# A change to a kernel

A Trainium2 kernel in raw Bass for eight cores. Each change is traced through the code before it is run; then its result is given, and at the end why.

## The inputs

The reference program's inputs, by name, type and shape, before any split over the cores:

~~~text
L0_attn_x: float32 [8, 512, 128]
L0_attn_Wq: float32 [128, 1024]
L0_attn_Wk: float32 [128, 1024]
L0_attn_Wv: float32 [128, 1024]
L0_attn_Wo: float32 [1024, 128]
L0_attn_rel_emb: float32 [32, 16]
L0_ffn_gate_w: float32 [2, 128]
L0_ffn_w1: float32 [2, 128, 512]
L0_ffn_b1: float32 [2, 512]
L0_ffn_w2: float32 [2, 512, 128]
L0_ffn_b2: float32 [2, 128]
L0_ffn_sw1: float32 [128, 512]
L0_ffn_sb1: float32 [512]
L0_ffn_sw2: float32 [512, 128]
L0_ffn_sb2: float32 [128]
L0_c: float32 [8, 128]
L0_wmod: float32 [128, 768]
~~~

## The kernel

This version passes the check below. Parts that the changes do not touch are left out, as marked.

~~~python
from contextlib import ExitStack
import numpy as np
import concourse.bass as bass
from concourse import mybir
F32 = mybir.dt.float32
F16 = mybir.dt.float16
BF16 = mybir.dt.bfloat16
ALU = mybir.AluOpType
ACT = mybir.ActivationFunctionType
AXX = mybir.AxisListType.X
CORES = 8
P = 128
S, D = 512, 128
H, DK = 16, 64
TPB = S // P
PAIRS = H // 2
# ... lines 17 to 22 left out
FAR = 91
BAND = 2 * FAR + P - 2
# ... lines 25 to 27 left out
K_HI, Q_HI, K_LO, Q_LO = range(4)
# ... lines 29 to 40 left out
WQ, WK, WV, WO = 0, P, 2 * P, 3 * P
W1 = PAIRS * PAIR_COLS
W2 = W1 + EXPERTS * HID
WCOLS = W2 + EXPERTS * HC * D
# ... lines 45 to 64 stand in the diff
    first = P * kt - FAR + 1
    q0, q1 = max(0, first), min(S, first + BAND)
    return q0, q1, q0 - first
# ... lines 68 to 94 left out
def adaln_program(nc, ins, consts, out):
# ... lines 96 to 100 left out
    with ctx:
# ... lines 102 to 104 left out
        def sem(name):
            return ctx.enter_context(nc.semaphore(name))
        twin = [ctx.enter_context(nc.psum_tensor(f"twin{i}", [P, 2 * S], F32)) for i in range(4)]
        bank = [twin[i // 2][:, i % 2 * S:i % 2 * S + S] for i in range(8)]
# ... lines 109 to 114 left out
        wqk_hi = sb("wqk_hi", [P, PAIRS * 2 * P], F16)
        w2_hi = sb("w2_hi", [P, WCOLS - W2], F16)
        w_lo = sb("w_lo", [P, WCOLS], F16)
        exp_bias = sb("exp_bias", [P, 1 + H * BAND])
# ... lines 119 to 124 left out
        probs = sb("probs", [P, 2 * TPB * S])
# ... lines 126 to 153 left out
        gate_diag = sb("gate_diag", [P, P])
# ... lines 155 to 159 left out
        ones = sb("ones", [P, P])
# ... lines 161 to 169 left out
        hid, hid_lo, xm = probs[:, 0:4 * S], probs_lo[:, 0:4 * S], probs_lo[:, 4 * S:8 * S]
        moe_T = sb("moe_T", [P, S])
        (tables_in, buckets_in, x_in, wmod_in, wmod_rest_in, indicator_in, keyrows_in, max_keys_in, bias_out, far_out,
         far_in, stored) = map(sem, ("tables_in", "buckets_in", "x_in", "wmod_in", "wmod_rest_in", "indicator_in",
                                     "keyrows_in", "max_keys_in", "bias_out", "far_out", "far_in", "stored"))
        spread_a = [sem("spread_a0"), sem("spread_a1")]
        spread_b = [sem("spread_b0"), sem("spread_b1")]
        first_spread = sem("first_spread")
        bias_in = [sem(f"bias_in{k}") for k in range(PAIRS)]
        w_in = [sem(f"w_in{k}") for k in range(PAIRS)]
        first_vo_in = sem("first_vo_in")
        ffn_in = [sem("ffn_in0"), sem("ffn_in1")]
        mrow_in = sem("mrow_in")
        first_topT_done, first_mrow_done, first_mrow_in = map(sem, ("first_topT_done", "first_mrow_done", "first_mrow_in"))
        exp_loaded, silu, mod_mm, mod_out, mod_ready = map(
            sem, ("exp_loaded", "silu", "mod_mm", "mod_out", "mod_ready"))
        rel_step, rel_turned, rel_mm, far_mm, bias_row = map(sem, ("rel_step", "rel_turned", "rel_mm", "far_mm", "bias_row"))
        far_step = sem("far_step")
        gates_ready, ffn_ready, gate_diff, gate_cast = sem("gates_ready"), sem("ffn_ready"), sem("gate_diff"), sem("gate_cast")
# ... lines 189 to 195 stand in the diff
              for ph in range(2)]
        (proj_done, scores_done, tops_done, top_done, topT_done, mrow_done, qkv_hi, qkv_lo, exp_done, band_done,
         lo_dve, lo_pool, pv_done, recip_done, norm_done, ctxT_done, ctx_out, wo_done) = map(
            sem, ("proj_done", "scores_done", "tops_done", "top_done", "topT_done", "mrow_done", "qkv_hi",
                  "qkv_lo", "exp_done", "band_done", "lo_dve", "lo_pool", "pv_done", "recip_done",
                  "norm_done", "ctxT_done", "ctx_out", "wo_done"))
        diag_done, spread_gate, wo_ready = sem("diag_done"), sem("spread_gate"), sem("wo_ready")
        ctx_right, attn_out, resid, x_kept = sem("ctx_right"), sem("attn_out"), sem("resid"), sem("x_kept")
        (gate_done, masked, up_done, hid_done, hid_lo_done, down_done, moe_done, moe_back, y_done) = map(
            sem, ("gate_done", "masked", "up_done", "hid_done", "hid_lo_done", "down_done", "moe_done", "moe_back",
                  "y_done"))
        block = ctx.enter_context(nc.Block())
        def st_bank(kt):
# ... lines 209 to 215 stand in the diff
            return s_twin(n, t)[:, hh * S:hh * S + S]
        def pv_bank(n, hh):
            return PROJ if n >= PAIRS - 2 and hh == 0 else PV
        CTX_BANKS = (TURN, PROJ)
        RESID_BANKS = (bank[3], bank[2])
        GATE_BANK, MOE_BANK = WOUT, PV
        UP_BANKS = (bank[0], bank[1], TURN)
        MOE_BACK = (PROJ, TURN)
        LN_BANKS = ((bank[0], bank[1]), (PROJ, TURN))
        LEFT, RIGHT = HALVES = slice(0, S // 2), slice(S // 2, S)
        LAST = PAIRS - 1
# ... lines 227 to 235 left out
        PROJECTIONS = FIRST_PROJECTIONS + [(n, k) for n in range(PAIRS) for k in range(3)
                                           if (n, k) not in FIRST_PROJECTIONS]
        COPIES = dict(zip(POOL_PARTS, (xn,)))
        def nth(n, k):
            return PROJECTIONS.index((n, k)) + 1
        def lo_part_done(n, k):
            for some, semaphore in ((ACT_PARTS, qkv_lo_act), (POOL_PARTS, qkv_lo_pool)):
                if (n, k) in some:
                    return semaphore, some.index((n, k)) + 1
            return qkv_lo, sum(p not in ACT_PARTS + POOL_PARTS for p in PROJECTIONS[:nth(n, k)])
        def projection_read(n, k):
            semaphore, count = lo_part_done(n, k)
            return (proj_copied if (n, k) in POOL_PARTS else semaphore), count
# ... lines 249 to 268 left out
        def biases_in(queue, n):
# ... lines 270 to 272 left out
            queue.dma_start(exp_bias[:, cols].rearrange("p (h c) -> p h c", h=2), toeplitz).then_inc(bias_in[n], 16)
# ... lines 274 to 276 left out
        def _(sp):
# ... lines 278 to 303 left out
            def spread_a_hi(n, h, signal):
                o, first = cols_a(n, h), part(n, K_HI).start
                sp.dma_start(op_a[0:DK, o:o + 2 * S], parts[h * DK:h * DK + DK, first:first + 2 * S]).then_inc(signal, 16)
            def spread_a_lo(n, h, signal):
                o, first = cols_a(n, h), part(n, K_HI).start
# ... lines 309 to 311 left out
            def spread_b_parts(n, h, signal):
                o, first = cols_b(n, h), part(n, Q_HI).start
                sp.dma_start(op_b[0:DK, o:o + 2 * S], parts[h * DK:h * DK + DK, first:first + 2 * S]).then_inc(signal, 16)
            def spread(n):
# ... lines 316 to 318 left out
                sp.wait_ge(*lo_part_done(n, 0))
                for h in range(2):
                    spread_a_lo(n, h, spread_a[n % 2])
                sp.wait_ge(*lo_part_done(n, 1))
# ... lines 323 to 332 left out
            sp.wait_ge(*lo_part_done(0, 0))
# ... lines 334 to 337 left out
            sp.wait_ge(*lo_part_done(0, 1))
# ... lines 339 to 361 left out
            for half in range(2):
                tiles = slice(half * TPB // 2, (half + 1) * TPB // 2)
                sp.wait_ge(y_done, half + 1)
                sp.dma_start(out_d[:, tiles, :], x[:, HALVES[half]].rearrange("p (t d) -> p t d", d=D)).then_inc(stored, 16)
            sp.wait_ge(stored, 32)
        @block.gpsimd
        def _(pool):
            def inverse_std(ph):
                pool.wait_ge(halves, 1)
                for half in range(2):
                    tiles = slice(2 * half, 2 * half + 2)
                    pool.wait_ge(ln[ph]["eps"], half + 1)
                    pool.tensor_tensor(rstd[:, tiles], var_eps[:, tiles], minus_half[:, tiles],
                                       ALU.pow).then_inc(ln[ph]["rstd"], 1)
            def pair_weights_lo(n, first=0, end=PAIR_COLS):
                if first == 0:
                    pool.wait_ge(wqk_hi_done, n + 1)
                    o = n * PAIR_COLS
                    mm = pool.tensor_tensor(w_lo[:, o:o + WV], w_raw[:, o:o + WV], qk_hi(n, 0, 2), ALU.subtract)
                if end > WV:
                    pool.wait_ge(*pair_loaded(n, WV))
                    o = n * PAIR_COLS + WV
                    mm = pool.tensor_tensor(w_lo[:, o:o + P], w_raw[:, o:o + P], w_top(o), ALU.subtract)
                mm.then_inc(w_lo_pool, 1)
            def far_constants():
                both, lo, rows = far[:, 0:2], far[:, 2:4], far[:, 4:6]
# ... lines 388 to 390 left out
                pool.tensor_tensor(lo, both, far_hi[:, :], ALU.subtract).then_inc(far_step, 1)
                pool.tensor_scalar(rows, far_hi[:, :], part_hi, None, ALU.mult)
                pool.wait_ge(far_step, 4)
                pool.tensor_scalar(both, lo, part_lo, None, ALU.mult).then_inc(far_step, 1)
                pool.wait_ge(far_step, 5)
                pool.tensor_tensor(rows, both, rows, ALU.add).then_inc(far_step, 1)
            def lo_part(n, k):
                pool.wait_ge(proj_copied, POOL_PARTS.index((n, k)) + 1)
# ... lines 399 to 409 left out
            pool.memset(ones[:, :], 1.0)
            inverse_std(0)
            pair_weights_lo(0, 0, WV)
            pool.wait_ge(tables_in, 16)
            far_constants()
            pair_weights_lo(0, WV)
# ... lines 416 to 433 stand in the diff
                                       ALU.subtract).then_inc(lo_pool, 1)
            def ffn_weights_lo(k):
                block = FFN_ORDER[k]
                o = W1 + block * PAIR_COLS
                cols = slice(o, o + PAIR_COLS)
                if o < W2:
                    pool.wait_ge(ffn_in[0], 16)
                    top = w_top(o, PAIR_COLS)
                else:
                    pool.wait_ge(ffn_hi_done, k // 2 + 1)
                    top = w2_hi[:, o - W2:o - W2 + PAIR_COLS]
                pool.tensor_tensor(w_lo[:, cols], w_raw[:, cols], top, ALU.subtract).then_inc(ffn_lo_done, 1)
# ... lines 446 to 450 left out
            def expert_constants():
                pool.wait_ge(gate_cast, 2)
                pool.tensor_tensor(gate_lo[:, :], gate32[:, :], gate_hi[:, :], ALU.subtract)
                pool.wait_ge(gates_ready, 1)
                pool.tensor_scalar(b2g[:, :], gates[:, 1:2], b2_sum[:, 1:2], None, ALU.mult).then_inc(ffn_ready, 1)
# ... lines 456 to 469 stand in the diff
                ffn_weights_lo(k)
        @block.scalar
        def _(act):
# ... lines 473 to 475 left out
            act.activation(cT[:, 2:3], minus_half[:, 0:1], ACT.Exp).then_inc(exp_loaded, 1)
            act.wait_ge(tables_in, 16)
            act.activation(cT[:, 1:2], tables[:, T_C:T_C + 1], ACT.Exp, scale=-1.0).then_inc(silu, 1)
# ... lines 479 to 483 left out
            def ffn_weights_hi(k):
                o = (FFN_ORDER[2 * k + 1] - FFN_BLOCKS // 2) * PAIR_COLS
# ... lines 486 to 488 left out
            def modulate_hi(ph, shift, scale):
                s = ln[ph]
                for half, psum in enumerate(LN_BANKS[ph]):
# ... lines 492 to 499 left out
            def exponentials(n, hh, kts):
                for kt in kts:
                    if kt == 0 and n > 0:
                        act.wait_ge(pv_done, 2 * n - 1 + hh)
                        act.wait_ge(lo_dve, lo_count(dve_lo_tiles, n - 1, hh))
# ... lines 505 to 511 stand in the diff
            def v_hi_part(n):
                act.wait_ge(proj_done, nth(n, 2))
                o = (n % RING) * 2 * TPB * VP
                act.activation(v_hi[:, o:o + 2 * TPB * VP].rearrange("p (a c) -> p a c", c=VP)[:, :, 0:DK],
                               proj_bank(n, 2)[:, :].rearrange("p (a c) -> p a c", c=DK), ACT.Copy).then_inc(qkv_hi, 1)
            def lo_part(n, k):
                act.wait_ge(rest_done, ACT_PARTS.index((n, k)) + 1)
# ... lines 519 to 526 left out
            def max_rows_out(n):
# ... lines 528 to 530 left out
                act.activation(max_row[:, :], TURN[0:2 * TPB, 0:P], ACT.Copy, scale=-1.0 / M_SCALE).then_inc(mrow_done, 1)
            def context_out(n):
                act.wait_ge(ctxT_done, n + 1)
                act.activation(ctxT[:, :], TURN[:, :], ACT.Copy).then_inc(ctx_out, 1)
# ... lines 535 to 537 left out
            act.activation(eb_row[:, :], WOUT[0:H, 0:OFFS], ACT.Exp).then_inc(bias_row, 1)
# ... lines 539 to 549 left out
            exponentials(0, 0, (0, 1))
            pair_hi_part(2, 0)
            exponentials(0, 0, (2,))
            pair_hi_part(2, 1)
            exponentials(0, 0, (3,))
            qk_weights_hi(3)
            act.wait_ge(ones_in_v, 1)
            v_hi_part(0)
            exponentials(0, 1, (0,))
            max_rows_out(1)
            exponentials(0, 1, (1,))
            v_hi_part(1)
            exponentials(0, 1, (2, 3))
            v_hi_part(2)
            for it in range(1, PAIRS):
                project = it + 2 < PAIRS
                exponentials(it, 0, (0, 1))
                if project:
                    pair_hi_part(it + 2, 0)
                if it + 3 < PAIRS:
                    qk_weights_hi(it + 3)
                if it == LAST:
# ... lines 572 to 596 stand in the diff
            act.wait_ge(ffn_ready, 1)
            for c in range(CHUNKS):
                e = (2, 0, 1)[c // HC]
# ... lines 600 to 614 left out
        def _(dve):
# ... lines 616 to 642 left out
            def normalise_rows(ph, tiles=range(TPB)):
                for t in tiles:
                    dve.wait_ge(ln[ph]["rstd"], t // 2 + 1)
                    dve.tensor_scalar(xn[:, t * P:t * P + P], row_tile(ph, t), mean_var[:, 2 * t:2 * t + 1],
                                      rstd[:, t:t + 1], ALU.subtract, ALU.mult).then_inc(ln[ph]["xn"], 1)
            def half_order(ph):
                return (1, 0) if ph == 0 else (0, 1)
            def modulated_rows(ph, shift, scale):
                for half in half_order(ph):
# ... lines 652 to 656 left out
                    dve.tensor_scalar(h32[:, cols], psum[:, cols], mod[:, scale:scale + 1], mod[:, shift:shift + 1],
                                      ALU.mult, ALU.add).then_inc(ln[ph]["h32"], 1)
            def modulated_lo(ph):
                for i, half in enumerate(half_order(ph)):
                    dve.wait_ge(ln[ph]["hi"], 2)
                    dve.wait_ge(ln[ph]["h32"], i + 1)
                    dve.tensor_tensor(hT_lo[:, HALVES[half]], h32[:, HALVES[half]], hT_hi[:, HALVES[half]],
                                      ALU.subtract).then_inc(ln[ph]["lo"], 1)
            def gates_from_mod():
                raw, size, sign = mod[:, 2:6:3], gates[:, 2:4], gates[:, 4:6]
                dve.wait_ge(mod_out, 1)
                dve.tensor_scalar(size, raw, -1.0, None, ALU.mult)
                dve.tensor_scalar(sign, raw, 0.0, 2.0, ALU.is_ge, ALU.mult)
                dve.tensor_scalar(mod[:, 4:5], mod[:, 4:5], 1.0, None, ALU.add)
                dve.drain()
                dve.tensor_tensor(size, size, raw, ALU.max)
                dve.tensor_scalar(sign, sign, -1.0, None, ALU.add)
                dve.drain()
                dve.tensor_scalar(size, size, 0.25, None, ALU.max)
                dve.drain()
                dve.tensor_tensor(gates[:, 0:2], size, sign, ALU.mult).then_inc(gates_ready, 1)
# ... lines 678 to 689 left out
            dve.tensor_tensor(cT[:, 1:2], tables[:, T_C:T_C + 1], cT[:, 2:3], ALU.mult).then_inc(silu, 1)
# ... lines 691 to 702 left out
            dve.tensor_tensor(far_of[:, :].rearrange("p (g h) -> p g h", g=2),
                              TURN[:, 0:H].rearrange("p (g h) -> p g h", g=2),
                              head_is.unsqueeze(1).to_broadcast([P, 2, HALF]), ALU.mult).then_inc(far_step, 1)
# ... lines 706 to 710 left out
            for g in range(2):
                dve.tensor_scalar(far_stage[:, g * S:g * S + S], indicator[:, :], far[:, 4 + g:5 + g], None,
                                  ALU.mult).then_inc(far_step, 1)
            def first_tops(hh):
                for t in range(TPB):
                    c = hh * TPB + t
                    dve.wait_ge(tops_done, c + 1)
                    dve.reduce_max(row_max[:, c:c + 1], FIRST_BANKS[t][:, :], AXX).then_inc(top_done, 1)
            def tops(n, t):
                if t == 0:
                    dve.wait_ge(topT_done, n)
                dve.wait_ge(tops_done, 8 * n + 2 * t + 2)
# ... lines 723 to 739 stand in the diff
                dve.wait_ge(qkv_hi, nth(n, k))
                dve.tensor_tensor(parts[:, part(n, LO_PART[k])], proj_bank(n, k)[:, :], parts[:, part(n, HI_PART[k])],
                                  ALU.subtract).then_inc(qkv_lo, 1)
            def v_lo_part(n):
                dve.wait_ge(qkv_hi, nth(n, 2))
                o, ol = (n % RING) * 2 * TPB * VP, (n % RING) * 2 * TPB * DK
                dve.tensor_tensor(v_lo[:, ol:ol + 2 * TPB * DK].rearrange("p (a c) -> p a c", c=DK),
                                  proj_bank(n, 2)[:, :].rearrange("p (a c) -> p a c", c=DK),
                                  v_hi[:, o:o + 2 * TPB * VP].rearrange("p (a c) -> p a c", c=VP)[:, :, 0:DK],
                                  ALU.subtract).then_inc(qkv_lo, 1)
            def gate_out_weights():
                for n in (LAST - 1, LAST):
                    dve.wait_ge(*pair_loaded(n, WO))
                dve.wait_ge(spread_gate, 1)
                weights = w_raw[:, (LAST - 1) * PAIR_COLS:(LAST + 1) * PAIR_COLS].rearrange("p (n c) -> p n c", n=2)
                dve.tensor_tensor(wo_gated[:, :].rearrange("p (n c) -> p n c", n=2), weights[:, :, WO:WO + P],
                                  TURN[:, 0:P].unsqueeze(1).to_broadcast([P, 2, P]), ALU.mult).then_inc(wo_ready, 1)
            def pv_tiles(n, hh):
                return pv_bank(n, hh)[:, 0:TPB * (DK + 1)].rearrange("p (t c) -> p t c", c=DK + 1)
            def reciprocals(n, hh):
                dve.wait_ge(pv_done, 2 * n + hh + 1)
                if 2 * n + hh > 0:
                    dve.wait_ge(norm_done, 2 * n + hh)
                dve.reciprocal(recip[:, :].unsqueeze(2), pv_tiles(n, hh)[:, :, DK:DK + 1]).then_inc(recip_done, 1)
            def normalise(n, hh, tiles=slice(0, TPB)):
                dve.wait_ge(recip_done, 2 * n + hh + 1)
                if hh == 0 and n > 0:
                    dve.wait_ge(ctxT_done, n)
                count = tiles.stop - tiles.start
                dve.tensor_tensor(ctx_n[:, :].rearrange("p (t c) -> p t c", c=P)[:, tiles, hh * DK:hh * DK + DK],
                                  pv_tiles(n, hh)[:, tiles, 0:DK],
                                  recip[:, tiles].unsqueeze(2).to_broadcast([P, count, DK]),
                                  ALU.mult).then_inc(norm_done, 1)
            first_tops(0)
            first_tops(1)
# ... lines 775 to 829 stand in the diff
            normalise(LAST, 1, slice(0, TPB // 2))
            normalise(LAST, 1, slice(TPB // 2, TPB))
            dve.wait_ge(ctxT_done, LAST + 2)
# ... lines 833 to 837 left out
            def mask(e, k):
# ... lines 839 to 841 left out
                dve.scalar_tensor_tensor(xm[:, o:o + S], GATE_BANK[:, :], 0.0, src[:, :],
                                         ALU.is_gt if e == 1 else ALU.is_le, ALU.mult).then_inc(masked, 1)
# ... lines 844 to 855 left out
            for half, source in enumerate(MOE_BACK):
# ... lines 857 to 861 left out
        def _(pe):
            def keep_warm(o, count):
                for _ in range(count):
# ... lines 865 to 868 left out
            def turn_rows(ph, half):
                for t in range(half * TPB // 2, (half + 1) * TPB // 2):
                    pe.wait_ge(ln[ph]["xn"], t + 1)
                    mm = pe.transpose(LN_BANKS[ph][half][:, t * P:t * P + P], xn[:, t * P:t * P + P], ident)
                mm.then_inc(ln[ph]["xT"], 1)
# ... lines 874 to 886 left out
            pe.matmul(TURN[:, 0:H], select, rel[:, :], start=True, stop=True).then_inc(far_mm, 1)
# ... lines 888 to 891 left out
            def wait_bank(n, k):
                before = [p for p in PROJECTIONS if nth(*p) < nth(n, k) and proj_bank(*p) is proj_bank(n, k)]
                if before:
                    pe.wait_ge(*projection_read(*before[-1]))
# ... lines 896 to 901 left out
            def v_passes(n, start):
                c = w_cols(n, WV)
                pe.wait_ge(*pair_split(n, WV))
                for t in range(TPB):
# ... lines 906 to 909 left out
                    mm = pe.matmul(o, hT_lo[:, rows], w_top(c.start), start=False, stop=t == TPB - 1)
                return mm
            def project(n, k):
                wait_bank(n, k)
                (v_passes(n, True) if k == 2 else q_or_k_passes(n, k, True)).then_inc(proj_done, 1)
            def project_hi(n, k):
                wait_bank(n, k)
                pe.wait_ge(wqk_hi_done, n + 1)
                mm = pe.matmul(proj_bank(n, k)[:, :], qk_hi(n, k), hT_hi[:, :], start=True, stop=True)
                mm.then_inc(proj_done, 1)
            def project_rest(n, k):
                pe.wait_ge(qkv_hi, nth(n, k))
                if k == 2:
# ... lines 923 to 926 left out
                    mm = v_passes(n, False)
                else:
                    pe.matmul(proj_bank(n, k)[:, :], minus_ident[:, :], parts[:, part(n, HI_PART[k])],
                              start=True, stop=False)
                    mm = q_or_k_passes(n, k, False)
                mm.then_inc(rest_done, 1)
            def first_rough_scores(hh, t):
                if hh == 1:
                    pe.wait_ge(top_done, TPB if t == 2 else t + 1)
                elif t == 0:
                    pe.wait_ge(qkv_hi, 2)
                elif t == 3:
                    pe.wait_ge(ln[0]["h32"], 2)
                head, q = slice(hh * DK, hh * DK + DK), part(0, Q_HI).start + t * P
                pe.matmul(FIRST_BANKS[t][:, :], parts[head, q:q + P], parts[head, part(0, K_HI)],
                          start=True, stop=True).then_inc(tops_done, 1)
# ... lines 943 to 949 stand in the diff
                if t == 0:
                    pe.wait_ge(qkv_hi, nth(n, 1))
                q = part(n, Q_HI).start + t * P
                for hh in range(2):
                    head = slice(hh * DK, hh * DK + DK)
                    pe.matmul(s_bank(n, t, hh)[:, :], parts[head, q:q + P], parts[head, part(n, K_HI)],
                              start=True, stop=True).then_inc(tops_done, 1)
            def scores(n, hh, kt):
# ... lines 958 to 963 stand in the diff
                    pe.wait_ge(*spread_a_done(n))
                if (n, hh, kt) == (0, 0, 1):
                    pe.wait_ge(mod_out, 1)
                a, b = cols_a(n, hh), cols_b(n, hh)
                keys, queries = op_a[:, a + kt * P:a + kt * P + P], op_a[:, a + S:a + 2 * S]
                pe.matmul(st_bank(kt)[:, :], keys, queries, start=True, stop=False)
                if kt == 0 and hh == 0:
                    if n == 0:
                        pe.wait_ge(first_mrow_in, 16)
                    else:
                        pe.wait_ge(*spread_b_done(n))
                        pe.wait_ge(mrow_in, 32 * n + 16)
                if (n, hh, kt) == (0, 1, 0):
                    pe.wait_ge(*spread_b_done(0))
                    pe.wait_ge(mrow_in, 16)
                keys, queries = op_b[0:B_ROWS, b + S + kt * P:b + S + kt * P + P], op_b[0:B_ROWS, b:b + S]
                pe.matmul(st_bank(kt)[:, :], keys, queries, start=False, stop=True).then_inc(scores_done, 1)
            def turn_tops(n):
                pe.wait_ge(top_done, 8 * n + 8)
                if n >= 3:
                    pe.wait_ge(ctx_out, n - 2)
# ... lines 985 to 1004 stand in the diff
                        vh, vl = v_hi[:, a * VP:a * VP + DK + 1], v_lo[:, a * DK:a * DK + DK]
                        pcol = (hh * TPB + kt) * S + t * P
                        p_hi = probs[:, pcol:pcol + P].bitcast(BF16)[:, 1:2 * P:2]
                        pe.matmul(pv_bank(n, hh)[:, o:o + DK + 1], p_hi, vh, start=kt == 0, stop=False)
# ... lines 1009 to 1015 stand in the diff
            def attend_last():
                n, hh = LAST, 1
                for kt in range(TPB):
                    for tiles, done in ((dve_lo_tiles(n, hh), lo_dve), (pool_lo_tiles(n, hh), lo_pool)):
                        if kt in tiles:
                            before = lo_count(dve_lo_tiles if done is lo_dve else pool_lo_tiles, n, 0)
                            pe.wait_ge(done, before + tiles.index(kt) + 1)
                    a = ((n % RING) * TPB + kt) * 2 + hh
                    vh, vl = v_hi[:, a * VP:a * VP + DK + 1], v_lo[:, a * DK:a * DK + DK]
                    for t in range(TPB):
                        o, pcol = t * (DK + 1), (hh * TPB + kt) * S + t * P
                        p_hi = probs[:, pcol:pcol + P].bitcast(BF16)[:, 1:2 * P:2]
                        pe.matmul(pv_bank(n, hh)[:, o:o + DK + 1], p_hi, vh, start=kt == 0 and t == 0, stop=False)
                        pe.matmul(pv_bank(n, hh)[:, o:o + DK], p_hi, vl, start=False, stop=False)
                        mm = pe.matmul(pv_bank(n, hh)[:, o:o + DK + 1], probs_lo[:, pcol:pcol + P], vh, start=False,
                                       stop=kt == TPB - 1 and t == TPB - 1)
                mm.then_inc(pv_done, 1)
# ... lines 1033 to 1040 stand in the diff
                    pe.wait_ge(ctx_out, n)
                for t in range(TPB):
                    mm = pe.transpose(TURN[:, t * P:t * P + P], ctx_n[:, t * P:t * P + P], ident)
                mm.then_inc(ctxT_done, 1)
            def out_product(n):
                o = n * PAIR_COLS + WO
                pe.wait_ge(ctx_out, n + 1)
                pe.matmul(WOUT[:, :], w_raw[:, o:o + P], ctxT[:, :], start=n == 0, stop=n == LAST - 2).then_inc(wo_done, 1)
            def token_product(n, half):
                for t in range(half * TPB // 2, (half + 1) * TPB // 2):
                    cols = slice(t * P, t * P + P)
                    mm = pe.matmul(RESID_BANKS[half][:, cols], ctxT[:, cols],
                                   wo_gated[:, (n - LAST + 1) * P:(n - LAST + 2) * P],
                                   start=False, stop=n == LAST and t % (TPB // 2) == 1)
                return mm
# ... lines 1056 to 1059 left out
            keep_warm(TURN, WARM_HEAD[4])
            for t in range(TPB):
                first_rough_scores(0, t)
            pe.wait_ge(ln[0]["lo"], 2)
# ... lines 1064 to 1067 left out
            pe.wait_ge(top_done, TPB)
# ... lines 1069 to 1072 left out
            project(1, 0)
            project(1, 1)
            pe.wait_ge(wmod_rest_in, 16)
            pe.wait_ge(top_done, 2 * TPB)
            for i in range(2, 6):
                mm = modulation(i)
            mm.then_inc(mod_mm, 1)
            pe.wait_ge(first_mrow_done, 1)
            turn_tops(0)
            rough_scores(1, 0)
            pe.wait_ge(bias_row, 1)
            rough_scores(1, 1)
# ... lines 1085 to 1088 left out
            scores(0, 0, 0)
            scores(0, 0, 1)
            rough_scores(1, 2)
            project(2, 0)
            scores(0, 0, 2)
            rough_scores(1, 3)
            project(2, 1)
            scores(0, 0, 3)
            project(0, 2)
            rough_scores(2, 0)
            scores(0, 1, 0)
            turn_tops(1)
            scores(0, 1, 1)
            project(1, 2)
            scores(0, 1, 2)
            rough_scores(2, 1)
# ... lines 1105 to 1152 stand in the diff
            pe.wait_ge(ctx_out, LAST)
            for half in range(2):
                token_product(LAST - 1, half)
            for half in range(2):
                pe.wait_ge(norm_done, 2 * LAST + 2 + half)
                for t in range(half * TPB // 2, (half + 1) * TPB // 2):
                    mm = pe.transpose(CTX_BANKS[half][:, t * P:t * P + P], ctx_n[:, t * P:t * P + P], ident)
                mm.then_inc(ctxT_done, 1)
            for half, (signal, count) in enumerate(((ctx_out, PAIRS), (ctx_right, 1))):
# ... lines 1162 to 1166 left out
                token_product(LAST, half).then_inc(resid, 1)
# ... lines 1168 to 1171 left out
            def up(c, passes=("hi", "lo")):
# ... lines 1173 to 1188 left out
                if "lo" in passes:
# ... lines 1190 to 1209 left out
            pe.wait_ge(ln[1]["lo"], 2)
# ... lines 1211 to 1218 left out
            for t in range(TPB):
# ... lines 1220 to 1222 left out
                mm = pe.transpose(o[:, t * P:t * P + P], moe_T[:, t * P:t * P + P], ident)
                if t % 2 == 1:
                    mm.then_inc(moe_back, 1)
# ... lines 1226 to 1260 left out
~~~

## The check

Each version is built for the chip and then run in the instruction-level simulator with its race detector on. The run must end, and the outputs must be finite and agree with the reference within bounds. A version can fail by a data race, a semaphore race, a deadlock, NaN or inf, wrong values, a read of memory that it has not written, or a refusal by the build. The simulator fills memory that was never written with NaN and refuses most reads of bytes that still belong to an earlier tile. The race detector takes semaphore waits and drains, with what follows from them, as order. Queue order serves between TensorE's matmuls and transposes, except in the row-tile case below; on another engine it does not order a compute instruction's write after an earlier compute instruction's read, whatever the distance. It also counts as data races, when nothing orders them, two engines on one PSUM bank and 32-partition quadrant, reads included; two matmuls from different row tiles of one tiling mode into one bank and quadrant; and two Pool instructions in which different Q7 cores both read or both write the same 16 partitions, the cores being counted from each operand's start partition. A wait on an engine's compute instruction covers its earlier compute instructions. Most reads of SBUF or PSUM bytes last written under another tensor's name are refused, padding included.

## Change 1, to the kernel above

~~~diff
--- before.py
+++ after.py
@@ -45,20 +45,15 @@
 FFN_BLOCKS = (WCOLS - W1) // PAIR_COLS
 WARM = (8, 3)
 WARM_HEAD = (11, 3, 2, 2, 4, 3)
-POOL_LO = ((2, 3), (2, 3))
-POOL_LO_BUT_LAST, POOL_LO_LAST = ((), ()), ((), (1,))
+POOL_LO = ((0, 1, 2, 3), (0, 1, 2, 3))
+POOL_LO_BUT_LAST, POOL_LO_LAST = ((0, 2), (0, 2)), ((0, 2), (0, 2))
 ACT_PARTS = ((0, 0), (0, 1))
 POOL_PARTS = ((1, 1),)
-DVE_BAND_LAST = (2, 3)
 FFN_ORDER = (2, 5, 0, 3, 1, 4)
 def pool_lo_tiles(n, hh):
     return {PAIRS - 2: POOL_LO_BUT_LAST, PAIRS - 1: POOL_LO_LAST}.get(n, POOL_LO)[hh]
 def dve_lo_tiles(n, hh):
     return [kt for kt in range(TPB) if kt not in pool_lo_tiles(n, hh)]
-def dve_bands(n, hh):
-    return DVE_BAND_LAST if (n, hh) == (PAIRS - 1, 1) else ()
-def pool_bands(n, hh):
-    return [kt for kt in range(TPB) if kt not in dve_bands(n, hh)]
 def lo_count(tiles, n, hh):
     return sum(len(tiles(i, j)) for i in range(n + 1) for j in range(2) if (i, j) <= (n, hh))
 def band_of(kt):
@@ -189,7 +184,7 @@
         wqk_hi_done, w_lo_pool = sem("wqk_hi_done"), sem("w_lo_pool")
         minus_filled, rest_done, qkv_lo_act = sem("minus_filled"), sem("rest_done"), sem("qkv_lo_act")
         proj_copied, qkv_lo_pool = sem("proj_copied"), sem("qkv_lo_pool")
-        band_dve = sem("band_dve")
+        exp_band = sem("exp_band")
         ffn_hi_done, ffn_lo_done = sem("ffn_hi_done"), sem("ffn_lo_done")
         ones_in_v, halves, idle_filled = sem("ones_in_v"), sem("halves"), sem("idle_filled")
         ln = [{k: sem(f"ln{ph}_{k}") for k in ("stats", "aggr", "eps", "rstd", "xn", "xT", "h32", "hi", "lo")}
@@ -209,7 +204,7 @@
             return bank[kt % 2]
         PV, PROJ, TURN, WOUT = bank[4], bank[5], bank[6], bank[7]
         FIRST_BANKS = (bank[2], bank[3], TURN, bank[1])
-        IDLE_ROUGH = ((1, 1), (1, 3), (2, 1), (2, 3), (3, 1))
+        IDLE_ROUGH = ((1, 1), (1, 3), (2, 1), (2, 3))
         def s_twin(n, t):
             return twin[3 if (n, t) in IDLE_ROUGH else 1]
         def s_bank(n, t, hh):
@@ -416,18 +411,10 @@
             pair_weights_lo(1)
             pair_weights_lo(2)
             lo_part(1, 1)
-            def numerators(n, hh):
-                if hh == 0:
-                    pool.wait_ge(bias_in[n], 16)
-                g2 = (2 * n + hh + 1) * BAND
-                for kt in pool_bands(n, hh):
-                    q0, q1, c0 = band_of(kt)
+            def lower_parts(n, hh):
+                for kt in pool_lo_tiles(n, hh):
                     o = (hh * TPB + kt) * S
                     pool.wait_ge(exp_done, 8 * n + 4 * hh + kt + 1)
-                    pool.tensor_tensor(probs[:, o + q0:o + q1], probs[:, o + q0:o + q1],
-                                       exp_bias[:, g2 - c0:g2 - c0 - (q1 - q0):-1], ALU.mult).then_inc(band_done, 1)
-                for kt in pool_lo_tiles(n, hh):
-                    o = (hh * TPB + kt) * S
                     pool.wait_ge(band_done, 8 * n + 4 * hh + kt + 1)
                     pool.tensor_tensor(probs_lo[:, o:o + S], probs[:, o:o + S],
                                        probs[:, o:o + S].bitcast(BF16)[:, 1:2 * S:2],
@@ -456,14 +443,19 @@
             for it in range(PAIRS):
                 if it == 4:
                     gate_difference()
-                if it == LAST:
-                    ffn_weights_lo(0)
-                numerators(it, 0)
+                lower_parts(it, 0)
                 if it + 3 < PAIRS:
                     pair_weights_lo(it + 3)
-                numerators(it, 1)
+                if it == LAST - 2:
+                    ffn_weights_lo(0)
+                if it == LAST - 1:
+                    ffn_weights_lo(1)
+                    ffn_weights_lo(2)
+                lower_parts(it, 1)
+                if it == LAST - 1:
+                    ffn_weights_lo(3)
             expert_constants()
-            for k in range(1, FFN_BLOCKS - 1):
+            for k in range(4, FFN_BLOCKS - 1):
                 ffn_weights_lo(k)
             inverse_std(1)
             for k in range(FFN_BLOCKS - 1, FFN_BLOCKS):
@@ -505,7 +497,12 @@
                         act.wait_ge(lo_pool, lo_count(pool_lo_tiles, n - 1, hh))
                     o = (hh * TPB + kt) * S
                     act.wait_ge(scores_done, 8 * n + 4 * hh + kt + 1)
-                    act.activation(probs[:, o:o + S], st_bank(kt)[:, :], ACT.Exp).then_inc(exp_done, 1)
+                    q0, q1, _ = band_of(kt)
+                    act.activation(st_bank(kt)[:, q0:q1], st_bank(kt)[:, q0:q1], ACT.Exp).then_inc(exp_band, 1)
+                    for a, b in ((0, q0), (q1, S)):
+                        if a < b:
+                            outside = act.activation(probs[:, o + a:o + b], st_bank(kt)[:, a:b], ACT.Exp)
+                    outside.then_inc(exp_done, 1)
             def pair_hi_part(n, k):
                 act.wait_ge(proj_done, nth(n, k))
                 act.activation(parts[:, part(n, HI_PART[k])], proj_bank(n, k)[:, :], ACT.Copy).then_inc(qkv_hi, 1)
@@ -572,25 +569,29 @@
                     act.wait_ge(gates_ready, 1)
                     act.activation(gate_diag[:, :], ident, ACT.Copy, scale=gates[:, 0:1]).then_inc(diag_done, 1)
                 exponentials(it, 0, (2, 3))
+                exponentials(it, 1, (0,))
                 if project:
                     pair_hi_part(it + 2, 1)
-                exponentials(it, 1, (0, 1))
                 if it < LAST:
                     max_rows_out(it + 1)
-                exponentials(it, 1, (2, 3))
+                exponentials(it, 1, (1,))
+                if it < LAST:
+                    context_out(it - 1)
+                exponentials(it, 1, (2,))
+                if project:
+                    v_hi_part(it + 2)
+                exponentials(it, 1, (3,))
                 if it == 5:
                     act.wait_ge(gate_diff, 1)
                     act.activation(gate_hi[:, :], ones[:, :], ACT.Copy, scale=gate_step[:, 0:1]).then_inc(gate_cast, 1)
                     act.activation(gate32[:, :], ones[:, :], ACT.Copy, scale=gate_step[:, 0:1]).then_inc(gate_cast, 1)
                 if 4 <= it < 7:
                     ffn_weights_hi(it - 4)
-                if project:
-                    v_hi_part(it + 2)
                 if it == LAST:
                     act.wait_ge(wo_done, PAIRS - 2)
                     for half in HALVES:
                         act.activation(attn_T[:, half], WOUT[:, half], ACT.Copy, scale=gates[:, 0:1]).then_inc(attn_out, 1)
-                context_out(it - 1)
+                    context_out(it - 1)
             act.wait_ge(ctxT_done, LAST + 1)
             act.activation(ctxT[:, LEFT], TURN[:, LEFT], ACT.Copy).then_inc(ctx_out, 1)
             modulate_hi(1, 3, 4)
@@ -723,17 +724,17 @@
                 dve.reduce_max(row_max[:, t:t + TPB + 1:TPB], s_twin(n, t)[:, :].rearrange("p (h c) -> p h c", c=S),
                                AXX).then_inc(top_done, 2)
             def band(n, hh, kt):
+                if (hh, kt) == (0, 0):
+                    dve.wait_ge(bias_in[n], 16)
                 q0, q1, c0 = band_of(kt)
                 o, g2 = (hh * TPB + kt) * S, (2 * n + hh + 1) * BAND
-                dve.wait_ge(exp_done, 8 * n + 4 * hh + kt + 1)
-                dve.tensor_tensor(probs[:, o + q0:o + q1], probs[:, o + q0:o + q1],
-                                  exp_bias[:, g2 - c0:g2 - c0 - (q1 - q0):-1], ALU.mult).then_inc(band_dve, 1)
+                dve.wait_ge(exp_band, 8 * n + 4 * hh + kt + 1)
+                dve.tensor_tensor(probs[:, o + q0:o + q1], st_bank(kt)[:, q0:q1],
+                                  exp_bias[:, g2 - c0:g2 - c0 - (q1 - q0):-1], ALU.mult).then_inc(band_done, 1)
             def lo(n, hh, kt):
                 o = (hh * TPB + kt) * S
-                if kt in dve_bands(n, hh):
-                    dve.wait_ge(band_dve, dve_bands(n, hh).index(kt) + 1)
-                else:
-                    dve.wait_ge(band_done, 8 * n + 4 * hh + kt + 1)
+                dve.wait_ge(exp_done, 8 * n + 4 * hh + kt + 1)
+                dve.wait_ge(band_done, 8 * n + 4 * hh + kt + 1)
                 dve.tensor_tensor(probs_lo[:, o:o + S], probs[:, o:o + S],
                                   probs[:, o:o + S].bitcast(BF16)[:, 1:2 * S:2], ALU.subtract).then_inc(lo_dve, 1)
             def pair_lo_part(n, k):
@@ -775,55 +776,72 @@
             pair_lo_part(1, 0)
             dve.wait_ge(mod_mm, 2)
             dve.tensor_copy(mod[:, 2:6], bank[1][:, 2:6]).then_inc(mod_out, 1)
+            def scaled_context(n, hh):
+                reciprocals(n, hh)
+                normalise(n, hh)
             tops(1, 0)
             tops(1, 1)
+            band(0, 0, 0)
             tops(1, 2)
+            band(0, 0, 1)
             pair_lo_part(2, 0)
+            band(0, 0, 2)
             tops(1, 3)
+            band(0, 0, 3)
             pair_lo_part(2, 1)
             v_lo_part(0)
-            for kt in dve_lo_tiles(0, 0):
-                lo(0, 0, kt)
+            band(0, 1, 0)
             tops(2, 0)
+            band(0, 1, 1)
             v_lo_part(1)
+            band(0, 1, 2)
+            band(0, 1, 3)
             tops(2, 1)
-            for i, kt in enumerate(dve_lo_tiles(0, 1)):
-                lo(0, 1, kt)
-                if i == 0:
-                    v_lo_part(2)
-            for it in range(1, PAIRS):
-                project, rate = it + 2 < PAIRS, it < LAST
-                if rate:
-                    tops(it + 1, 2)
-                reciprocals(it - 1, 0)
-                normalise(it - 1, 0)
-                if it == LAST:
-                    gates_from_mod()
-                if project:
-                    pair_lo_part(it + 2, 0)
-                if rate:
-                    tops(it + 1, 3)
-                for i, kt in enumerate(dve_lo_tiles(it, 0)):
-                    lo(it, 0, kt)
-                    if it == LAST and i == 1:
-                        reciprocals(it - 1, 1)
-                        normalise(it - 1, 1)
-                        gate_out_weights()
-                if it < LAST:
-                    reciprocals(it - 1, 1)
-                if project:
-                    pair_lo_part(it + 2, 1)
-                    tops(it + 2, 0)
-                if it < LAST:
-                    normalise(it - 1, 1)
-                if project:
-                    tops(it + 2, 1)
-                for i, kt in enumerate(dve_lo_tiles(it, 1)):
-                    if kt in dve_bands(it, 1):
-                        band(it, 1, kt)
-                    lo(it, 1, kt)
-                    if project and i == 0:
-                        v_lo_part(it + 2)
+            v_lo_part(2)
+            for it in range(1, LAST - 1):
+                scaled_context(it - 1, 0)
+                band(it, 0, 0)
+                band(it, 0, 1)
+                tops(it + 1, 2)
+                pair_lo_part(it + 2, 0)
+                band(it, 0, 2)
+                band(it, 0, 3)
+                tops(it + 1, 3)
+                scaled_context(it - 1, 1)
+                band(it, 1, 0)
+                pair_lo_part(it + 2, 1)
+                band(it, 1, 1)
+                tops(it + 2, 0)
+                band(it, 1, 2)
+                v_lo_part(it + 2)
+                band(it, 1, 3)
+                tops(it + 2, 1)
+            def bands_and_lower_part(n, hh, first):
+                for kt in (first, first + 1):
+                    band(n, hh, kt)
+                lo(n, hh, first + 1)
+            n = LAST - 1
+            scaled_context(n - 1, 0)
+            band(n, 0, 0)
+            band(n, 0, 1)
+            tops(LAST, 2)
+            lo(n, 0, 1)
+            band(n, 0, 2)
+            band(n, 0, 3)
+            tops(LAST, 3)
+            lo(n, 0, 3)
+            scaled_context(n - 1, 1)
+            bands_and_lower_part(n, 1, 0)
+            bands_and_lower_part(n, 1, 2)
+            n = LAST
+            scaled_context(n - 1, 0)
+            gates_from_mod()
+            bands_and_lower_part(n, 0, 0)
+            bands_and_lower_part(n, 0, 2)
+            scaled_context(n - 1, 1)
+            gate_out_weights()
+            bands_and_lower_part(n, 1, 0)
+            bands_and_lower_part(n, 1, 2)
             reciprocals(LAST, 0)
             normalise(LAST, 0)
             reciprocals(LAST, 1)
@@ -943,7 +961,7 @@
             def rough_scores(n, t):
                 if (n, t) in ((1, 0), (2, 0)):
                     pe.wait_ge(top_done, 8 * n - 2)
-                elif (n, t) in ((1, 1), (2, 1), (3, 1)):
+                elif (n, t) in ((1, 1), (2, 1)):
                     pe.wait_ge(mrow_done, n)
                 else:
                     pe.wait_ge(top_done, 8 * n + 2 * t - 2 * (n in (1, 2)))
@@ -958,6 +976,7 @@
                 idx = 8 * n + 4 * hh + kt
                 if idx >= 2:
                     pe.wait_ge(exp_done, idx - 1)
+                    pe.wait_ge(band_done, idx - 1)
                 if (n, hh, kt) == (0, 0, 0):
                     pe.wait_ge(first_spread, 3 * 16)
                 elif kt == 0 and hh == (n == 0):
@@ -985,20 +1004,20 @@
                 elif n > 1:
                     pe.wait_ge(mrow_done, n)
                 pe.transpose(TURN[0:2 * TPB, 0:P], row_max[:, :], ident).then_inc(topT_done, 1)
-            def attend(n, hh):
-                pe.wait_ge(lo_dve, lo_count(dve_lo_tiles, n, hh))
-                pe.wait_ge(lo_pool, lo_count(pool_lo_tiles, n, hh))
-                pe.wait_ge(band_done, lo_count(pool_bands, n, hh))
-                if n >= PAIRS - 2:
-                    pe.wait_ge(*lo_part_done(LAST, 2))
-                    pe.wait_ge(norm_done, 2 * n + hh - 1)
-                else:
-                    pe.wait_ge(*lo_part_done(n, 2))
-                    if n == 0 and hh == 0:
-                        pe.wait_ge(*projection_read(2, 1))
-                    if 2 * n + hh > 0:
-                        pe.wait_ge(norm_done, 2 * n + hh)
-                for t in range(TPB):
+            def attend(n, hh, tiles=range(TPB)):
+                if tiles[0] == 0:
+                    pe.wait_ge(lo_dve, lo_count(dve_lo_tiles, n, hh))
+                    pe.wait_ge(lo_pool, lo_count(pool_lo_tiles, n, hh))
+                    if n >= PAIRS - 2:
+                        pe.wait_ge(*lo_part_done(LAST, 2))
+                        pe.wait_ge(norm_done, 2 * n + hh - 1)
+                    else:
+                        pe.wait_ge(*lo_part_done(n, 2))
+                        if n == 0 and hh == 0:
+                            pe.wait_ge(*projection_read(2, 1))
+                        if 2 * n + hh > 0:
+                            pe.wait_ge(norm_done, 2 * n + hh)
+                for t in tiles:
                     o = t * (DK + 1)
                     for kt in range(TPB):
                         a = ((n % RING) * TPB + kt) * 2 + hh
@@ -1009,7 +1028,8 @@
                         pe.matmul(pv_bank(n, hh)[:, o:o + DK], p_hi, vl, start=False, stop=False)
                         mm = pe.matmul(pv_bank(n, hh)[:, o:o + DK + 1], probs_lo[:, pcol:pcol + P], vh, start=False,
                                        stop=kt == TPB - 1)
-                mm.then_inc(pv_done, 1)
+                if tiles[-1] == TPB - 1:
+                    mm.then_inc(pv_done, 1)
             def keep_x(half):
                 pe.wait_ge(top_done, 8 * PAIRS)
                 pe.matmul(RESID_BANKS[half][:, HALVES[half]], ident, x[:, HALVES[half]], start=True, stop=False)
@@ -1033,8 +1053,6 @@
             def turn_context(n):
                 pe.wait_ge(norm_done, 2 * n + 2)
                 pe.wait_ge(mrow_done, min(n + 3, PAIRS))
-                if n == 0:
-                    pe.wait_ge(top_done, 8 * 3 + 4)
                 if n == LAST - 1:
                     pe.wait_ge(wo_ready, 1)
                 if n > 0:
@@ -1105,48 +1123,56 @@
             scores(0, 1, 3)
             attend(0, 0)
             project(2, 2)
-            for it in range(1, PAIRS):
-                more, rate = it + 2 < PAIRS, it < LAST
+            FRONT, BACK = range(TPB // 2), range(TPB // 2, TPB)
+            for it in range(1, LAST):
+                more = it + 2 < PAIRS
                 scores(it, 0, 0)
-                if rate:
-                    rough_scores(it + 1, 2)
+                if it >= 2:
+                    out_product(it - 2)
                 scores(it, 0, 1)
+                rough_scores(it + 1, 2)
                 if more:
                     project(it + 2, 0)
-                if it == LAST:
-                    attend(it - 1, 1)
                 scores(it, 0, 2)
-                if rate:
-                    rough_scores(it + 1, 3)
+                attend(it - 1, 1, FRONT)
                 scores(it, 0, 3)
-                if it < LAST:
-                    attend(it - 1, 1)
+                rough_scores(it + 1, 3)
+                attend(it - 1, 1, BACK)
+                scores(it, 1, 0)
                 if more:
                     project(it + 2, 1)
-                if it == LAST:
-                    keep_x(0)
-                    pe.wait_ge(diag_done, 1)
-                    pe.wait_ge(ctx_out, LAST - 1)
-                    pe.matmul(TURN[:, 0:P], ones[:, :], gate_diag[:, :], start=True, stop=True).then_inc(spread_gate, 1)
-                scores(it, 1, 0)
-                if rate:
-                    turn_tops(it + 1)
+                turn_tops(it + 1)
                 scores(it, 1, 1)
                 if more:
                     rough_scores(it + 2, 0)
-                if it >= 2:
-                    out_product(it - 2)
+                turn_context(it - 1)
                 scores(it, 1, 2)
+                if more:
+                    project(it + 2, 2)
+                attend(it, 0, FRONT)
                 scores(it, 1, 3)
-                if it == LAST:
-                    keep_x(1)
                 if more:
                     rough_scores(it + 2, 1)
-                    project(it + 2, 2)
-                attend(it, 0)
-                if it < LAST:
-                    turn_context(it - 1)
+                attend(it, 0, BACK)
+            scores(LAST, 0, 0)
+            out_product(LAST - 2)
+            scores(LAST, 0, 1)
+            scores(LAST, 0, 2)
+            attend(LAST - 1, 1, FRONT)
+            scores(LAST, 0, 3)
+            attend(LAST - 1, 1, BACK)
+            keep_x(0)
+            pe.wait_ge(diag_done, 1)
+            pe.wait_ge(ctx_out, LAST - 1)
+            pe.matmul(TURN[:, 0:P], ones[:, :], gate_diag[:, :], start=True, stop=True).then_inc(spread_gate, 1)
+            scores(LAST, 1, 0)
+            scores(LAST, 1, 1)
+            scores(LAST, 1, 2)
+            scores(LAST, 1, 3)
+            keep_x(1)
+            attend(LAST, 0)
             pe.wait_ge(exp_done, 8 * PAIRS)
+            pe.wait_ge(band_done, 8 * PAIRS)
             pe.wait_ge(top_done, 8 * PAIRS)
             turn_context(LAST - 1)
             attend_last()
~~~

### Trace

1. Hunks in order.
 - Constants: `POOL_LO` becomes all four tiles, the last two pairs split (0, 2) to Pool and (1, 3) to DVE. `dve_bands` and `pool_bands` go.
 - Semaphores: `band_dve` out, `exp_band` in.
 - `IDLE_ROUGH` loses (3, 1), so that rough score moves from twin 3 (banks 6, 7) to twin 1 (banks 2, 3).
 - Pool: `numerators` becomes `lower_parts` (no band product); the FFN lower weights move earlier.
 - ACT `exponentials`: the band is exponentiated in place in `st_bank(kt)`, counted on `exp_band`; the columns outside it then go to `probs`, counted on `exp_done`. `context_out` and `v_hi_part` move.
 - DVE `band` multiplies from `st_bank(kt)` into `probs` and counts `band_done`; `lo` waits `exp_done` and `band_done`. The main loop is reordered.
 - PE: `scores` waits `band_done` too; `attend` is split FRONT/BACK; `turn_context` loses a `top_done` wait; the loop is reordered.

2. Sizes of the split. `BAND = 2 * FAR + P - 2` is 182 + 126 = 308. With `first = P * kt - FAR + 1`:
 - kt 0: first = -90, q0 = 0, q1 = 218; outside is (218, 512).
 - kt 1: first = 38, q1 = 346; outside is (0, 38) and (346, 512).
 - kt 2: first = 166, q1 = 474; outside is (0, 166) and (474, 512).
 - kt 3: first = 294, q1 = 512; outside is (0, 294).
 Every tile has an outside part, so `outside` is always bound and `exp_done` rises once per tile. The old counts on `exp_done` still fit.

3. Operand legality. ACT reads and writes PSUM in F32, a 4-byte write. DVE's product takes one PSUM operand (`st_bank`) and one SBUF operand (`exp_bias`), within the limit of one PSUM tensor. Pool's `lower_parts` touches only `probs` and `probs_lo`. Nothing is refused here.

4. Does anything keep ACT and DVE apart on `st_bank(kt)`? The ACT lines are `act.activation(st_bank(kt)[:, q0:q1], st_bank(kt)[:, q0:q1], ACT.Exp).then_inc(exp_band, 1)`, then `act.activation(probs[:, o + a:o + b], st_bank(kt)[:, a:b], ACT.Exp)`. The DVE lines are `dve.wait_ge(exp_band, 8 * n + 4 * hh + kt + 1)` and a read of `st_bank(kt)[:, q0:q1]`.
 For (0, 0, 0): the bank is `bank[0]`. ACT finishes columns 0 to 217 and raises `exp_band` to 1, and next reads columns 218 to 511 of bank 0. DVE, past `exp_band >= 1`, reads columns 0 to 217 of bank 0. Both use all 128 partitions, so all four quadrants. The columns are disjoint but the bank is one. The Trainium skill's PSUM page states that any two different engines on one bank and quadrant collide, reads against reads included and disjoint columns no excuse. The check counts the pair as a data race.

5. Could an earlier DVE wait cover the outside reads? Before `band(0, 0, 0)` stands `tops(1, 1)`, waiting `tops_done` 8 + 2 + 2 = 12. That comes from `rough_scores(1, 1)`, which PE issues before `scores(0, 0, 0)`; it says nothing of ACT's exponentials of this tile. `bias_in[0]` is a DMA count. For `band(0, 0, 1)`, `tops(1, 2)` needs `rough_scores(1, 2)`, issued after `scores(0, 0, 1)`, and idx 1 carries no `exp_done` wait. So nothing orders the outside reads of tile 0 or 1 before the bands.
 In the reverse direction, ACT has no wait on `band_done` between the in-place Exp and the outside Exp. The pair is unordered both ways.

6. A middle trip, it = 3, tile (3, 0, 2): idx 26. DVE waits `exp_band >= 27` after `pair_lo_part(5, 0)`, whose `qkv_hi` wait refers to `pair_hi_part(5, 0)`, issued by ACT after `exponentials(3, 0, (0, 1))`. That covers idx 24 and 25 only. The outside reads of idx 26, columns 0 to 165 and 474 to 511 of bank 0, follow `exp_band` 27 with no order against DVE.
 Last, (7, 1, 3), idx 63: `band` waits `exp_band >= 64`; the `exp_done` wait sits in `lo`, which `bands_and_lower_part` calls after both bands. Too late to order them.

7. Is PE's reuse of the bank covered? `scores` waits `exp_done` and `band_done` at idx - 1, so tile idx - 2 is fully read by both engines. This closes for PE against either; it does not reach the pair in step 4.

8. Does `probs` reuse hold? `exponentials` at kt = 0 waits `pv_done`, `lo_dve` and `lo_pool` of the previous pair before the in-place Exp, and `band` follows `exp_band`, so its write inherits those waits. `lo` and `lower_parts` wait on both `exp_done` and `band_done`. `attend` drops its band wait, but each tile has one lower part, in `lo_dve` or `lo_pool`, that followed the band. This closes.

9. Does the new PE order lock up? At it = 3: `turn_tops(4)` needs `top_done` 40, from `tops(4, 3)`, whose rough score comes before BACK of `attend(2, 1)`. `turn_context(2)` needs `norm_done` 6 from `scaled_context(2, 1)`, which needs only that `attend`, and `mrow_done` 5 from `max_rows_out(4)`, after `exponentials(3, 1, (0,))`. `scores(3, 1, 0)` precedes it on PE. `context_out(2)` after tile 1 then has its transpose. `scores(3, 1, 2)` needs band (3, 1, 0), already reachable. No cycle in the printed lines; `wait_bank`'s bank choice partly rests on omitted lines.

10. Twin 3 after the change. `out_product(0)` at it = 2 overwrites WOUT. The last rough score there is (2, 3), read by `tops(2, 3)`, and `turn_tops(2)` at it = 1 waits `top_done` 24 first. The removed `pe.wait_ge(top_done, 8 * 3 + 4)` guarded (3, 1), which is no longer on TURN. This closes. Pool's FFN blocks 1 and 3 at it = 6 need `ffn_hi_done` 1 and 2, raised by ACT at it = 4 and 5.

11. Weighing. One fault was found: ACT's outside reads and DVE's band read share a bank with no order between them, from the first tile and on every tile whose wait is `exp_band` alone. It follows from the missing order on any schedule. No hang or wrong operand competes with it. The forecast is a data race reported on PSUM bank 0 or 1 between the scalar and vector engines.

Verdict before the run: it fails with a data race (chance of passing: 4 in 100).

### Result

The version failed with a data race.

~~~text
PsumBankConflict: PSUM bank conflict (core 0): DVE READ(twin0) and the earlier Activation READ(twin0) both use PSUM bank 0, partitions 0-31, and nothing orders them: the earlier instruction is Activation instruction #22 and engine DVE is only synchronized with Activation instructions through #21.
Prior Instruction I-474 : ACT Activation out=[dt.float32@probs_set+218:[[4096, 128], [1, 294]]] in=[dt.float32@twin0_set+218:[[1024, 128], [1, 294]], 0, 1, 0] func=ActivationFunctionType.Exp  update:S[exp_done]++1
Current Instruction I-983 : DVE TensorTensor wait:S[exp_band]>=1 out=[dt.float32@probs_set:[[4096, 128], [1, 218]]] in=[dt.float32@twin0_set:[[1024, 128], [1, 218]], dt.float32@exp_bias_set+218:[[4929, 128], [-1, 218]]] op=AluOpType.mult  update:S[band_done]++1
~~~

## Trying a fix

Steps 4 and 5 found this: I-474 is ACT's outside read (columns 218 to 511, `exp_done`), I-983 is `band(0, 0, 0)`, and `exp_band` 1 reaches only Activation #21, not #22. `band` must wait `exp_done`, which every tile raises after its last ACT read.

~~~diff
--- before.py
+++ after.py
@@ -185,5 +185,4 @@
         minus_filled, rest_done, qkv_lo_act = sem("minus_filled"), sem("rest_done"), sem("qkv_lo_act")
         proj_copied, qkv_lo_pool = sem("proj_copied"), sem("qkv_lo_pool")
-        exp_band = sem("exp_band")
         ffn_hi_done, ffn_lo_done = sem("ffn_hi_done"), sem("ffn_lo_done")
         ones_in_v, halves, idle_filled = sem("ones_in_v"), sem("halves"), sem("idle_filled")
@@ -499,5 +498,5 @@
                     act.wait_ge(scores_done, 8 * n + 4 * hh + kt + 1)
                     q0, q1, _ = band_of(kt)
-                    act.activation(st_bank(kt)[:, q0:q1], st_bank(kt)[:, q0:q1], ACT.Exp).then_inc(exp_band, 1)
+                    act.activation(st_bank(kt)[:, q0:q1], st_bank(kt)[:, q0:q1], ACT.Exp)
                     for a, b in ((0, q0), (q1, S)):
                         if a < b:
@@ -729,5 +728,5 @@
                 q0, q1, c0 = band_of(kt)
                 o, g2 = (hh * TPB + kt) * S, (2 * n + hh + 1) * BAND
-                dve.wait_ge(exp_band, 8 * n + 4 * hh + kt + 1)
+                dve.wait_ge(exp_done, 8 * n + 4 * hh + kt + 1)
                 dve.tensor_tensor(probs[:, o + q0:o + q1], st_bank(kt)[:, q0:q1],
                                   exp_bias[:, g2 - c0:g2 - c0 - (q1 - q0):-1], ALU.mult).then_inc(band_done, 1)
~~~

`exp_done` at this count covers the in-place Exp and every outside read of the tile, so DVE enters the bank after ACT has left it, and the same line serves all 64 tiles. ACT has no wait between the in-place Exp and the outside ones, so no new cycle arises. `scores` already waits `band_done` before reuse. The remaining risk is a second fault that the first one hid, likely in left-out bank or ring waits under the reordered loops. Chance of passing: 82 in 100.

The patched version passed the check.

The run confirms that with `band` waiting on `exp_done` no conflict is left on any tile, and that the reordered loops, left-out lines included, hold no second fault that the check reports; the patched version was not run on a chip. It cures the fault and adds no order that the bank rule does not need. It gives up the separate `exp_band` signal, and with it the overlap of the band product with the outside reads.

## Why change 1 failed

The deciding rule stands on the PSUM page of the Trainium skill: two engines on one bank and quadrant conflict, read against read, disjoint columns included. Before the change, the band product read and wrote `probs` in SBUF, so ACT alone read the attention scores in `st_bank(kt)`.

A chip would be harmed if the two overlapped: the page reports ScalarE-read with VectorE-read raising `PSUM_COLLISION` on 20/20 executes and mostly returning wrong data. Overlap is to be expected where DVE already stands at the `exp_band` wait, as the outside read is ACT's next instruction after the increment (not run on a chip).

The trace in hindsight. The trace's forecast was right. Steps 4 and 5 decided it, and the message names exactly that pair. One detail of step 10 is false: the waits on `ffn_hi_done` 1 and 2 belong to the calls `ffn_weights_lo(1)` and `ffn_weights_lo(3)`, which by `FFN_ORDER` are blocks 5 and 3; block 1 is call 4, which waits on `ffn_in[0]` alone. The counts and trips given there hold.

Recounted: the bands of step 2 are 0–218, 38–346, 166–474 and 294–512; index 26 waits for 27, index 63 for 64; `tops(1, 1)` waits for 12.

The patched version bears out step 8 and settles the doubt of step 9 in the simulator: with `band` waiting on `exp_done`, the `probs` reuse and the PE order ran through. Step 9 rested partly on left-out lines for `wait_bank`, and said so.

To carry over. When one tile's work in a PSUM bank is split between two engines by columns, check that the accesses that share a 32-partition quadrant are all ordered. It is enough that the second engine waits on a count raised by the first engine's last such access, or by a later compute instruction or drain of that engine, not merely by the write of the columns it needs, or that the first engine's remaining accesses wait until the second is done.
